# A change to a kernel

A Trainium2 kernel in raw Bass. Each change is traced through the code before it is run; then its result is given, and at the end why.

## The inputs

From the reference program:

~~~python
kernel_name = 'mk_gps_d1_gnn_r8_19b7ab'
~~~

The reference program's inputs, by name, type and shape:

~~~text
x: float32 [2500, 256]
src: int32 [42500]
dst: int32 [42500]
edge_attr_18: float32 [42500, 18]
edge_attr_256: float32 [42500, 256]
edge_attr_54: float32 [42500, 54]
L0_gnn_w_f1a: float32 [54, 64]
L0_gnn_w_f1b: float32 [64, 256]
L0_gnn_w_f2a: float32 [18, 64]
L0_gnn_w_f2b: float32 [64, 256]
L0_gnn_c1_wl: float32 [256, 256]
L0_gnn_c1_bl: float32 [256]
L0_gnn_c1_wr: float32 [256, 256]
L0_gnn_c2_wl: float32 [256, 256]
L0_gnn_c2_bl: float32 [256]
L0_gnn_c2_wr: float32 [256, 256]
L0_gnn_lin1_w: float32 [256, 256]
L0_gnn_lin1_b: float32 [256]
L0_gnn_lin2_w: float32 [256, 256]
L0_gnn_lin2_b: float32 [256]
L0_gnn_cat_w: float32 [512, 256]
L0_gnn_cat_b: float32 [256]
L0_gnn_gn_w: float32 [256]
L0_gnn_gn_b: float32 [256]
L0_gnn_gn_ms: float32 [256]
L0_mix_wq: float32 [256, 256]
L0_mix_bq: float32 [256]
L0_mix_wk: float32 [256, 256]
L0_mix_bk: float32 [256]
L0_mix_wv: float32 [256, 256]
L0_mix_bv: float32 [256]
L0_mix_wo: float32 [256, 256]
L0_mix_bo: float32 [256]
L0_ffn_W_gat: float32 [256, 16]
L0_ffn_att_src: float32 [4, 4]
L0_ffn_att_dst: float32 [4, 4]
L0_ffn_b_gat: float32 [16]
L0_ffn_ln_gamma: float32 [16]
L0_ffn_ln_beta: float32 [16]
L0_ffn_W1: float32 [4, 256, 512]
L0_ffn_b1: float32 [4, 512]
L0_ffn_W2: float32 [4, 512, 256]
L0_ffn_b2: float32 [4, 256]
L0_ffn_edge_index: int32 [2, 131072]
~~~

## The kernel

This version passes the check below. Parts that the changes do not touch are left out, as marked.

~~~python
from contextlib import ExitStack
import numpy as np
import concourse.bass as bass
from concourse import mybir
ALU = mybir.AluOpType
ACT = mybir.ActivationFunctionType
F32 = mybir.dt.float32
BF16 = mybir.dt.bfloat16
I32 = mybir.dt.int32
F22 = mybir.dt.float32r
AX = mybir.AxisListType.X
RMAX = bass.bass_isa.ReduceOp.max
P = 128
N = 2500
C = 256
NB = 125
T = N // NB
NW = 500
NC = N // NW
BW = NW // NB
E1 = 42500
CT = 7
CH = P * CT
NCH = 48
WIN = 64
NWIN = NCH
DEPTH = 3
KV = 4
# ... lines 29 to 41 left out
DH = N // DW
# ... lines 43 to 56 left out
        self.eng, self.sem, self.base, self.k = eng, sem, 0, 0
    def did(self, ins):
        ins.then_inc(self.sem, 1)
        self.k += 1
# ... lines 61 to 67 left out
def build(nc, x, src, dst, ea54, ea256, edges, wf1aT, wf1b, wlrT, lin, catw, vecs,
          wkv, bkv, wq, wo, wgat, atts, attd, bgat, lng, lnb,
          w1, b1, w2, b2, out):
    with ExitStack() as ctx:
        def sb(name, shape, dt=F32):
            return ctx.enter_context(nc.sbuf_tensor(name, shape, dt))
        def sem(name):
            return ctx.enter_context(nc.semaphore(name))
        psum = ctx.enter_context(nc.psum_tensor("psum", [P, 8, 512], F32))
        bank = [psum[:, i, :] for i in range(8)]
        xn_rows_d = nc.dram_tensor("xn_rows", [N, C], F32).ap()
        source_rows_d = nc.dram_tensor("source_rows", [N, TS], F32).ap()
        dest_rows_d = nc.dram_tensor("dest_rows", [N, TD], F32).ap()
        counts_d = nc.dram_tensor("counts", [RB, RB], F32).ap()
        segment_maxima_d = nc.dram_tensor("segment_maxima", [N, HEADS], F32).ap()
        x_rows = sb("x_rows", [P, T, C])
        xT = sb("xT", [P, 2, N])
        ident = sb("ident", [P, P])
        iota = sb("iota", [P, DW])
        hmask = sb("hmask", [P, P])
        both = sb("both_windows", [P, WIN])
        stats = sb("stats", [P, T, 6])
        mv = sb("mv", [P, T, 2])
        sd = sb("sd", [P, T])
        rs = sb("rs", [P, T])
# ... lines 93 to 104 stand in the diff
        cellf = sb("cellf", [P, 8])
        celli = sb("celli", [P, 8], I32)
        basei = sb("basei", [1, NWIN], I32)
        basef = sb("basef", [1, NWIN])
        nrel = sb("nrel", [P, NCH, CT])
        nrel_w = nrel[:, :, :]
        second_feature = sb("second_feature", [P, NW])
        digit_pairs = sb("digit_pairs", [P, RB, 2], BF16)
        cnt_upper = sb("cnt_upper", [P, CCOLS], BF16)
# ... lines 114 to 121 stand in the diff
        wsum = [shared[:, 4 * P * i:4 * P * i + 4 * P] for i in range(2)]
        fraw = shared[:, 8 * P:8 * P + 2 * FT * P]
        feat = [fraw[:, FT * P * i:FT * P * i + FT * P].rearrange("p (t e) -> p t e", t=FT) for i in range(2)]
        parts = sb("parts", [P, 2 * CH], F22)
        wf = sb("filter_weights", [P, C])
# ... lines 127 to 129 left out
        LOW = 20608
        low = sb("low", [P, LOW])
        HIGH = 13440
        high = sb("high", [P, HIGH])
        def cut(buf, off, *shape, dt=None):
            n = int(np.prod(shape))
            v = buf[:, off:off + n]
            if dt is not None:
                v = v.bitcast(dt)
                if dt == BF16:
                    shape = shape[:-1] + (shape[-1] * 2,)
            if len(shape) == 1:
                return v
            names = "abcd"[:len(shape)]
            return v.rearrange(f"p ({' '.join(names)}) -> p {' '.join(names)}",
                               **{c: s for c, s in zip(names[1:], shape[1:])})
        HTW = N + WIN
        hT = cut(low, 0, 4, HTW)
        o = 4 * HTW
        mixT = cut(low, o, 2, N); o += 2 * N
        folded = cut(low, o, 4, 2, C); o += 4 * 2 * C
        cat_s = cut(low, o, 4, C); o += 4 * C
        wo_s = cut(low, o, 2, C); o += 2 * C
        wq_s = cut(low, o, 2, C); o += 2 * C
# ... lines 154 to 165 stand in the diff
        wf1 = cnt_lower[:, 0:2 * (54 + C)].bitcast(F32)
        Y = cut(low, 0, T, NEXP, C)
        max_table = cut(low, 0, N, HEADS)
        max_table_flat = cut(low, 0, N * HEADS)
        max_reduced = cut(low, N * HEADS, N * HEADS)
        max_candidate = cut(low, N * HEADS, N)
        niota = cut(low, N * HEADS + N, N)
        o = 0
        msgs = [cut(high, o + i * CT * 2 * C, CT, 2 * C) for i in range(DEPTH)]; o += DEPTH * CT * 2 * C
# ... lines 175 to 180 stand in the diff
        o = 4096
        HT = cut(high, o, 2, N)
        rows2 = cut(high, o, T, C); o += T * C
        L = cut(high, o, 4, NW); o += 4 * NW
        KEYS = HIGH - EC
        assert o <= KEYS
# ... lines 187 to 189 left out
        assert o <= HIGH, o
# ... lines 191 to 214 left out
        assert GATS <= KEYS
# ... lines 216 to 227 left out
        assert o <= 4096 + T * C, o
        o = GATS
        zeros = cut(high, o, DW); o += DW
        assert o <= HIGH, o
# ... lines 232 to 241 left out
        t1 = cut(high, o, T); o += T
        t2 = cut(high, o, T); o += T
        assert o <= 2048
        def col(i, mm):
# ... lines 246 to 252 stand in the diff
        vector_steps_second_half = sem("vector_steps_second_half")
        waits_passed = sem("waits_passed")
        scalar_steps = sem("scalar_steps")
        folds_multiplied = sem("folds_multiplied")
        folds_copied = sem("folds_copied")
        stats_ready = sem("stats_ready")
        deviation_ready = sem("deviation_ready")
        rows_normalised = sem("rows_normalised")
        rows_stored = sem("rows_stored")
        rows_transposed = sem("rows_transposed")
# ... lines 263 to 273 stand in the diff
        normaliser_taken = sem("normaliser_taken")
        normaliser_inverted = sem("normaliser_inverted")
        attention_normalised = sem("attention_normalised")
        mix_taken = sem("mix_taken")
# ... lines 278 to 357 left out
        @block.sync
        def _(sp):
            for g in range(NC):
                for b in ROWS:
# ... lines 362 to 377 stand in the diff
                    sp.dma_start(xn_v[b, BW * g:BW * g + BW, :], rows_n[b, BW * g:BW * g + BW, :]).then_inc(rows_stored, 16)
            for j in range(AHEAD):
# ... lines 380 to 386 stand in the diff
                        q = p * NCH + i * IDX + j
                        c = i * IDX + j
                        sp.wait_ge(filters_multiplied, q * 2 + 2)
                        ft = ea54[bass.ds(c, 1)].rearrange("o f t p -> (o f) t p")
# ... lines 391 to 398 left out
                        sp.dma_start(gate[j % DEPTH], ea256[bass.ds(c, 1)].rearrange("o p (t c) -> (o p) t c", t=CT)
# ... lines 400 to 431 left out
            sp.dma_start(last[:, 0:TS], source_rows_d[N - 1, :].partition_broadcast(P)).then_inc(last_source_loaded, 16)
# ... lines 433 to 441 left out
            for g in range(NC):
                sp.wait_ge(rows_finished, g + 1)
                for b in ROWS:
                    sp.dma_start(out_v[b, BW * g:BW * g + BW, :], x_rows[b, BW * g:BW * g + BW, :]).then_inc(output_stored, 16)
            sp.wait_ge(output_stored, 32 * NC)
        @block.gpsimd
        def _(pool):
# ... lines 449 to 458 left out
            pool.wait_ge(rows_stored, 32 * NC)
            pool.wait_ge(window_bases_ready, 1)
            npass = pool.value_load(celli[0:1, 0:1], min_val=1, max_val=N // WIN + 1)
            with pool.Fori(0, npass) as p:
                with pool.Fori(0, NCH // IDX) as i:
                    for j in range(IDX):
                        pool.wait_ge(indices_loaded[j], (p * (NCH // IDX) + i) * 16 + 16)
                        pool.wait_ge(messages_summed, p * NCH + i * IDX + (j + 1))
                        pool.sem_inc(waits_passed, 1)
                        for t in range(CT):
# ... lines 469 to 478 left out
            with pool.If(wide):
                pool.wait_ge(tables_stored, 32)
                with pool.Fori(0, EC) as c:
                    pool.wait_ge(slow_sources_ready, c + 1)
                    pool.sem_inc(waits_passed, 1)
# ... lines 484 to 489 left out
            def gathers(r, b):
                pool.wait_ge(round_indices_ready, r + 1)
                pool.sem_inc(waits_passed, 1)
# ... lines 493 to 501 left out
            with pool.Fori(0, NC) as n:
                for h in range(2):
                    pool.wait_ge(last_expert_taken, n * 2 + (h + 1))
                    v = Y[0:NB, bass.ds(n * BW + 2 * h, 2), NEXP - 1, :]
# ... lines 506 to 508 left out
        def _(pe):
            pe.wait_ge(constants_made, 1)
            def turn_rows(rows, g, ready, used, banks):
                pe.wait_ge(rows_normalised, ready + BW * (g + 1))
                for k in range(2):
                    u = used + 2 * g + k
                    if 2 * g + k >= len(banks):
                        pe.wait_ge(transposes_copied, u - len(banks) + 1)
                    for b in range(BW):
                        ins = pe.transpose(banks[(2 * g + k) % len(banks)][:, NB * b:NB * b + NB],
                                           rows[0:NB, BW * g + b, P * k:P * k + P], ident[0:NB, 0:NB])
                    ins.then_inc(rows_transposed, 1)
# ... lines 521 to 562 stand in the diff
                if k == 0:
                    pe.wait_ge(mix_taken, m * 2 + 2)
                elif k in (1, 2):
                    pe.wait_ge(q_feature_ready, m * 2 + k)
                elif k in (3, 5):
# ... lines 568 to 572 left out
                if k < 2:
                    for kk in range(2):
                        ins = pe.matmul(bank[7][:, 0:NW], wq_s[:, kk, P * k:P * k + P], xT[:, kk, NW * n:NW * n + NW],
                                        start=(kk == 0), stop=(kk == 1))
                elif k < 6:
                    c = k // 2 - 1
                    ins = pe.matmul(bank[7][:, 0:NW], kvbd[:, c, 1 - k % 2, :], q_feature[c], start=True, stop=True)
                else:
                    mm = k - 6
                    for kk in range(2):
# ... lines 583 to 589 stand in the diff
            def filters(q, use, j):
                pe.wait_ge(features_loaded[j % 2], use * 32 + 32)
                for h, tiles in enumerate((((0, 0, 0), (2, 64, 0), (1, 0, 1), (3, 64, 1)),
                                           ((4, 0, 3), (5, 64, 2), (6, 64, 3)))):
                    pe.wait_ge(messages_ready, q * 2 + (h + 1))
                    for t, r, slot in tiles:
                        s = t + h
                        ins = pe.matmul(bank[2 + s // 2][:, C * (s % 2):C * (s % 2) + C],
                                        feat[j % 2][r:r + 54, slot, :], wf[r:r + 54, :], start=True, stop=True)
                    ins.then_inc(filters_multiplied, 1)
            def sums(q, j):
                pe.wait_ge(window_copied, q + 1)
                pe.wait_ge(windows_selected, q + 1)
                for h, tiles in enumerate((range(0, 4), range(4, CT))):
                    pe.wait_ge(messages_ready, q * 2 + (h + 3))
                    for t in tiles:
                        g = slice(WIN * (t % 2), WIN * (t % 2) + WIN)
                        ins = pe.matmul(bank[j % 2][g, :], sel[j % 2][:, t, :], msgs[j % DEPTH][:, t, :],
                                        start=(t < 2), stop=(t >= CT - 2), skip_group_check=True)
                ins.then_inc(messages_summed, 1)
            def turn_window(v, w):
                pe.wait_ge(window_copied, v + 3)
                pe.wait_ge(window_added, v + 2)
                for f in range(4):
                    ins = pe.matmul(bank[6][:, WIN * f:WIN * f + WIN], wsum[w % 2][:, P * f:P * f + P], both[:, :],
# ... lines 615 to 626 left out
            with pe.Fori(0, NC) as n:
                for u in range(4):
                    pe.wait_ge(dense_biased, n * 4 + (u + 1))
                    for k in range(2):
                        pe.matmul(bank[u][:, 0:NW], folded[:, u - u % 2 + 1, k, P * (u % 2):P * (u % 2) + P],
                                  xT[:, k, bass.ds(n * NW, NW)], start=(k == 0), stop=False)
                pe.wait_ge(window_added, npass * NWIN + 2)
                pe.sem_inc(waits_passed, 1)
                for u in range(4):
                    for k in range(2):
                        ins = pe.matmul(bank[u][:, 0:NW], folded[:, u - u % 2, k, P * (u % 2):P * (u % 2) + P],
# ... lines 638 to 640 left out
                for k in range(4):
                    pe.wait_ge(dense_leaky, n * 4 + (k + 1))
                    for mm in range(2):
                        ins = pe.matmul(bank[4 + mm][:, 0:NW], cat_s[:, k, P * mm:P * mm + P], L[:, k, :],
# ... lines 645 to 647 left out
            def turn_back(g):
                pe.wait_ge(sum_by_feature_ready, g + 1)
                for t in range(BW * g, BW * g + BW):
# ... lines 651 to 656 left out
            def table(g):
                pe.wait_ge(transposes_copied, 2 * NC + 2 * g + 2)
                for t in range(BW * g, BW * g + BW):
                    for k in range(2):
                        ins = pe.matmul(bank[4][0:NB, 24 * t:24 * t + 24], xT[:, k, NB * t:NB * t + NB], wg[:, k, :],
# ... lines 662 to 695 left out
            def hidden(e, n, r, h):
                for mm in range(HM):
                    pe.wait_ge(hidden_ready, r * 8 + (h * 4 + mm + 1))
                    for k in range(2):
                        ins = pe.matmul(bank[mm][:, 0:HALF],
                                        W1s[e % 2][:, k, P * mm:P * mm + P],
                                        xT[:, k, bass.ds(n * NW + h * HALF, HALF)],
# ... lines 703 to 740 left out
            for b in range(BW):
# ... lines 742 to 751 left out
        def _(act):
            act.sem_inc(messages_ready, 2)
            act.sem_inc(filters_multiplied, 4)
            act.sem_inc(messages_summed, DEPTH)
            act.sem_inc(window_copied, 2)
            act.sem_inc(window_added, 2)
            act.sem_inc(window_transposed, 2)
            act.sem_inc(outer_summed, 2)
            act.sem_inc(counts_summed, 2)
            act.sem_inc(expert_taken, 2)
            act.sem_inc(expert_multiplied, 2)
            act.sem_inc(hidden_ready, 4)
            act.sem_inc(dense_biased, 4)
            act.sem_inc(cat_taken, 2)
            act.sem_inc(cat_multiplied, 2)
            act.sem_inc(windows_moved, 1)
            act.sem_inc(attention_normalised, 2)
            act.sem_inc(mix_taken, 2)
            act.sem_inc(normaliser_taken, 2)
            def deviation(k, g):
                b = slice(BW * g, BW * g + BW)
                act.wait_ge(stats_ready, NC * k + g + 1)
                act.activation(sd[0:NB, b], mv[0:NB, b, 1], ACT.Sqrt, bias=epsc[0:NB, :]).then_inc(deviation_ready, 1)
            def turned(g, used, banks):
                for k in range(2):
                    act.wait_ge(rows_transposed, used + 2 * g + k + 1)
                    act.copy(xT[:, k, NW * g:NW * g + NW],
                             banks[(2 * g + k) % len(banks)][:, 0:NW]).then_inc(transposes_copied, 1)
            deviation(0, 0)
            for g in range(NC):
# ... lines 782 to 798 stand in the diff
                if k in (3, 5):
                    return
                act.wait_ge(mixer_multiplied, p * MIXER + (i + 1))
                if k < 2:
# ... lines 803 to 812 left out
            npass = act.value_load(celli[0:1, 0:1], min_val=1, max_val=N // WIN + 1)
            def select(p, c, j):
                q = p * NCH + c
                act.wait_ge(messages_summed, q + 2)
                for t in range(CT):
                    ins = act.activation(sel[j][:, t, :], iota[:, 0:WIN], ACT.Abs,
# ... lines 819 to 822 left out
            def square(p, c, d):
                q = p * NCH + c
                for h, ts in enumerate((slice(0, 4), slice(4, CT))):
                    act.wait_ge(first_messages_ready, q * 2 + (h + 1))
                    act.activation(gate[d][:, ts, :], gate[d][:, ts, :], ACT.Square).then_inc(gates_squared, 1)
            def copy_window(p, w, b):
                act.wait_ge(messages_summed, p * NCH + (w + 1 + DEPTH))
                act.wait_ge(window_transposed, p * NWIN + (w + 1))
                act.copy(wsum[b], bank[b]).then_inc(window_copied, 1)
# ... lines 832 to 846 left out
            with act.Fori(0, NC) as n:
                act.wait_ge(cat_multiplied, n * 2 + 2)
                for u in range(4):
                    act.wait_ge(dense_multiplied, n * 4 + (u + 1))
                    act.activation(L[:, u, :], bank[u][:, 0:NW], ACT.Identity,
                                   bias=fbias[:, u:u + 1]).then_inc(dense_biased, 1)
                for mm in range(2):
                    act.wait_ge(cat_multiplied, n * 2 + (mm + 3))
                    act.activation(HT[:, mm, bass.ds(n * NW, NW)], bank[4 + mm][:, 0:NW], ACT.Identity,
                                   bias=col(CCAT, mm)).then_inc(cat_taken, 1)
            act.wait_ge(graphnorm_steps, 1)
            act.activation(cols[:, 2 * CVAR:2 * CVAR + 2], cols[:, 2 * CVAR:2 * CVAR + 2], ACT.Sqrt,
                           bias=epsc[:, :]).then_inc(graphnorm_root, 1)
            act.wait_ge(graphnorm_coefficients, 1)
            for g in range(NC):
                for mm in range(2):
                    v = HT[:, mm, NW * g:NW * g + NW]
                    ins = act.activation(v, v, ACT.Identity, bias=col(CBB, mm), scale=col(CA, mm))
# ... lines 865 to 873 left out
            def gelus(e, r, h):
                act.wait_ge(expert_multiplied, r * 2 + (h + 1))
                for mm in range(HM):
                    act.wait_ge(hidden_multiplied, r * 8 + (h * 4 + mm + 1))
                    act.activation(hid[h][:, mm, :], bank[mm][:, 0:HALF],
                                   ACT.Gelu, bias=b1c[:, e * HM + mm:e * HM + mm + 1]).then_inc(hidden_ready, 1)
# ... lines 880 to 890 left out
            def last_results(n):
                for h in range(2):
                    act.wait_ge(expert_multiplied, 2 * (ROUNDS + n) + h + 3)
                    act.copy(Y[0:NB, n * BW + 2 * h:n * BW + 2 * h + 2, NEXP - 1, :],
# ... lines 895 to 904 left out
            act.copy(vsum[0:DH * TS, :], bank[6][0:DH * TS, 0:DW]).then_inc(value_sums_copied, 1)
# ... lines 906 to 917 left out
        def _(dve):
            st = Steps(dve, vector_steps)
            TT, TS1, STT = dve.tensor_tensor, dve.tensor_scalar, dve.scalar_tensor_tensor
            st.did(dve.memset(epsc[:, :], EPS))
# ... lines 922 to 928 stand in the diff
            dve.wait_ge(constants_made, 3)
            TT(both[:, :], ident[:, 0:WIN], ident[:, WIN:2 * WIN], ALU.add).then_inc(constants_made, 1)
            def measure_windows():
                dve.wait_ge(destinations_loaded, 16)
# ... lines 933 to 937 left out
            def measure(rows, g):
                for t in range(BW * g, BW * g + BW):
                    st.did(dve.bn_stats(stats[0:NB, t, :], rows[0:NB, t, :]))
                st.settle()
                for t in range(BW * g, BW * g + BW):
                    ins = dve.bn_aggr(mv[0:NB, t, :], stats[0:NB, t, :])
                ins.then_inc(stats_ready, 1)
            def normalise(rows, out_rows, k, g):
                b = slice(BW * g, BW * g + BW)
                dve.wait_ge(deviation_ready, NC * k + g + 1)
                st.then(dve.reciprocal(rs[0:NB, b], sd[0:NB, b]))
                for t in range(BW * g, BW * g + BW):
                    TS1(out_rows[0:NB, t, :], rows[0:NB, t, :], mv[0:NB, t, 0:1], rs[0:NB, t:t + 1],
                        ALU.subtract, ALU.mult).then_inc(rows_normalised, 1)
            for g in range(NC):
                dve.wait_ge(x_loaded[g], 32)
                measure(x_rows, g)
                if g:
                    normalise(x_rows, rows_n, 0, g - 1)
            normalise(x_rows, rows_n, 0, NC - 1)
            def place_windows():
                dve.wait_ge(reduced_over_partitions, 1)
                st.did(TT(nrel_w, nrel_w, over(ared[:, 0:NWIN], P, NWIN, CT), ALU.add))
# ... lines 961 to 963 left out
                st.then(TS1(celli[:, 1:2], celli[:, 0:1], WIN.bit_length() - 1, None, ALU.arith_shift_right))
                st.did(TS1(celli[:, 0:1], celli[:, 1:2], 1.0, None, ALU.add))
                st.did(TS1(nrel[:, :, :], nrel[:, :, :], -1.0, None, ALU.mult))
                st.did(TS1(basef[:, :], ared[0:1, 0:NWIN], -1.0, None, ALU.mult))
                st.settle()
                dve.tensor_copy(basei[:, :], basef[:, :]).then_inc(window_bases_ready, 1)
            dve.wait_ge(weights_loaded[0], 16 * 2)
            def key_map(t):
# ... lines 972 to 1005 stand in the diff
                if k < 2:
                    dve.wait_ge(q_exponent, m * 2 + (k + 1))
                    STT(q_feature[k], q_feature[k], 1.0, bank[7][:, 0:NW], ALU.min, ALU.add).then_inc(q_feature_ready, 1)
                elif k in (2, 4):
# ... lines 1010 to 1017 left out
            npass = dve.value_load(celli[0:1, 0:1], min_val=1, max_val=N // WIN + 1)
            v0 = st.base + st.k
            halves = (slice(0, 4), slice(4, CT))
            banks = (psum[:, 2:4, :].rearrange("p b (t c) -> p (b t) c", c=C),
                     psum[:, 4:6, :].rearrange("p b (t c) -> p (b t) c", c=C)[:, 1:CT - 3, :])
            def chunk(p, c, use, j):
                d, q = j % DEPTH, p * NCH + c
                dve.wait_ge(gate_loaded[d], use * 16)
                dve.wait_ge(sources_gathered[d], use * (16 * CT))
# ... lines 1027 to 1035 left out
            def add_window(p, c, w):
# ... lines 1037 to 1039 left out
                dve.sem_inc(waits_passed, 1)
                at = dve.value_load(basei[0:1, bass.ds(c, 1)], min_val=0, max_val=N)
                TT(hT[:, :, bass.ds(at, WIN)], hT[:, :, bass.ds(at, WIN)],
                   bank[6][:, 0:4 * WIN].rearrange("p (f w) -> p f w", f=4), ALU.add).then_inc(window_added, 1)
            U3 = NCH // DEPTH
            with dve.Fori(0, npass) as p:
# ... lines 1046 to 1054 left out
                st.did(TS1(nrel[:, :, :], nrel[:, :, :], float(WIN), None, ALU.add))
                st.then(TS1(basef[:, :], basef[:, :], float(WIN), float(N), ALU.add, ALU.min))
# ... lines 1057 to 1062 left out
            st.did(dve.memset(shared[:, :], 0.0))
            st.then(TS1(emask, edst, float(N), None, ALU.is_lt))
            A, B = cnt_a[:, 0:EC], cnt_b[:, 0:EC]
            st.then(STT(A, esrc, float(N - 1), emask, ALU.is_ge, ALU.mult))
            st.did(TT(emask, emask, A, ALU.subtract))
            st.then(STT(ekey, edst, 4096.0, esrc, ALU.mult, ALU.add))
            st.did(STT(ekey, ekey, 1.0, emask, ALU.add, ALU.mult))
            dve.tensor_reduce(small[:, 0:1], emask, AX, ALU.add).then_inc(windows_measured, 1)
            st.then(STT(B, edst, 1.0, A, ALU.add, ALU.mult))
            dve.sem_inc(windows_measured, 1)
            st.then(TS1(cnt_a, cnt_b, -0.5, 1.0 / RB, ALU.add, ALU.mult))
            st.then(TS1(cnt_a, cnt_a, -0.5, MAGIC, ALU.add, ALU.add))
            st.then(TS1(cnt_a, cnt_a, -MAGIC, None, ALU.add))
            st.then(STT(cnt_b, cnt_a, -float(RB), cnt_b, ALU.mult, ALU.add))
            st.did(dve.tensor_copy(cnt_upper[:, :], cnt_a))
            st.then(TS1(cnt_lower[:, :], cnt_b, -1.0, None, ALU.add))
            dve.wait_ge(reduced_over_partitions, 2)
            S0 = 8 * SORTED
            st.did(TS1(cellf[:, 1:2], ared[:, 0:1], 1.0 / 8, -(S0 - 7.5) / 8 - 0.5, ALU.mult, ALU.add))
            st.then(TS1(cellf[:, 2:3], ared[:, 0:1], 1.0 / G, -(G * ROUNDS - G + 0.5) / G - 0.5, ALU.mult, ALU.add))
            st.then(TS1(cellf[:, 1:3], cellf[:, 1:3], MAGIC, None, ALU.add))
            st.then(TS1(cellf[:, 1:3], cellf[:, 1:3], -MAGIC, 1.0, ALU.add, ALU.max))
            st.then(dve.tensor_copy(celli[:, 1:3], cellf[:, 1:3]))
            dve.sem_inc(waits_passed, 1)
            srem = dve.value_load(celli[0:1, 1:2], min_val=1, max_val=EC // 8 - SORTED)
            v0 = v0 + st.k
            def sort_step(st, s):
                st.did(dve.max(srt[:, :], ekey))
                st.settle()
                dve.sem_inc(waits_passed, 1)
                st.did(dve.match_replace(ekey, srt[:, :], ekey, 0.0))
                st.then(dve.tensor_copy(kbuf[:, bass.ds(s * 8, 8)], srt[:, :]))
                dve.sem_inc(waits_passed, 1)
            def leaky(n):
                for u in range(4):
                    dve.wait_ge(dense_biased, n * 4 + (u + 5))
                    STT(L[:, u, :], L[:, u, :], 0.1, L[:, u, :], ALU.mult, ALU.max).then_inc(dense_leaky, 1)
            def measure_features(n):
                dve.wait_ge(cat_taken, n * 2 + 4)
                for mm in range(2):
                    st.did(dve.bn_stats(gstat[:, mm, bass.ds(n, 1), :].rearrange("p o s -> p (o s)"),
                                        HT[:, mm, bass.ds(n * NW, NW)]))
# ... lines 1105 to 1117 left out
            dve.sem_inc(waits_passed, 1)
            for mm in range(2):
                st.did(dve.bn_aggr(gmv[:, mm, :], gstat[:, mm, :, :]))
            st.settle()
            st.then(STT(cols[:, 2 * CMU:2 * CMU + 2], gmv[:, :, 0], -1.0, cols[:, 2 * CGM:2 * CGM + 2],
                        ALU.mult, ALU.mult))
            st.then(TT(cols[:, 2 * CA:2 * CA + 2], gmv[:, :, 0], cols[:, 2 * CMU:2 * CMU + 2], ALU.add))
            st.then(TT(cols[:, 2 * CA:2 * CA + 2], cols[:, 2 * CA:2 * CA + 2], cols[:, 2 * CA:2 * CA + 2], ALU.mult))
            TT(cols[:, 2 * CVAR:2 * CVAR + 2], gmv[:, :, 1], cols[:, 2 * CA:2 * CA + 2], ALU.add).then_inc(graphnorm_steps, 1)
            dve.wait_ge(graphnorm_steps, 1)
            dve.wait_ge(graphnorm_root, 1)
            st.then(dve.reciprocal(cols[:, 2 * CA:2 * CA + 2], cols[:, 2 * CVAR:2 * CVAR + 2]))
            st.then(TT(cols[:, 2 * CA:2 * CA + 2], cols[:, 2 * CA:2 * CA + 2], cols[:, 2 * CGW:2 * CGW + 2], ALU.mult))
            st.then(TT(cols[:, 2 * CBB:2 * CBB + 2], cols[:, 2 * CA:2 * CA + 2], cols[:, 2 * CMU:2 * CMU + 2], ALU.mult))
            TT(cols[:, 2 * CBB:2 * CBB + 2], cols[:, 2 * CBB:2 * CBB + 2], cols[:, 2 * CGB:2 * CGB + 2],
# ... lines 1133 to 1150 left out
            for g in range(NC):
                for t in range(BW * g, BW * g + BW):
                    dve.wait_ge(sum_transposed, t + 1)
                    TT(x_rows[0:NB, t, :], bank[t % 4][0:NB, 0:C], x_rows[0:NB, t, :], ALU.add).then_inc(sum_rows_ready, 1)
                dve.wait_ge(sum_rows_ready, BW * (g + 1))
# ... lines 1156 to 1168 left out
            dve.sem_inc(waits_passed, 1)
# ... lines 1170 to 1176 left out
            TS1(logit_ends[0:NB, 4:8], logit_ends[0:NB, 4:8], -1.0, None, ALU.mult).then_inc(logits_reduced, 1)
# ... lines 1178 to 1183 left out
            st.then(TS1(cellf[:, 3:4], cellf[:, 3:4], SAFE, None, ALU.is_gt))
            dve.tensor_copy(celli[:, 3:4], cellf[:, 3:4]).then_inc(span_compared, 1)
            dve.wait_ge(span_compared, 1)
            dve.sem_inc(waits_passed, 1)
            wide = dve.value_load(celli[0:1, 3:4], min_val=0, max_val=1)
            with dve.If(wide):
# ... lines 1190 to 1193 left out
                for b in range(1, -(-N // P)):
                    w = min(P, N - P * b)
                    slow_steps.did(TS1(niota[:, P * b:P * b + w], iota[:, 0:w], float(P * b), None, ALU.add))
                dve.wait_ge(slow_edges_loaded, 32)
                slow_steps.settle()
                with dve.Fori(0, EC) as c:
                    slow_steps.restart(c * (4 + 2 * HEADS) + (1 + -(-N // P)))
# ... lines 1201 to 1203 left out
                    slow_steps.then(TS1(srel[:, 0:1], srel[:, 0:1], float(N - 1), None, ALU.min))
# ... lines 1205 to 1207 left out
                    for h in range(HEADS):
                        slow_steps.then(TS1(max_candidate, niota, sdf, srel[:, h:h + 1], ALU.is_equal, ALU.mult))
                        slow_steps.then(TT(max_table[:, :, h], max_table[:, :, h], max_candidate, ALU.max))
                dve.sem_inc(slow_maxima_by_partition, 1)
                dve.wait_ge(slow_maxima_loaded, 16)
                slow_steps.restart(EC * (4 + 2 * HEADS) + (1 + -(-N // P)))
# ... lines 1214 to 1216 left out
            STT(td[0:NB, :, 4:8], td[0:NB, :, 4:8], 0.2, td[0:NB, :, 4:8], ALU.mult, ALU.max).then_inc(tables_ready, 1)
            dve.wait_ge(tables_ready, 2)
            rem = dve.value_load(celli[0:1, 2:3], min_val=1, max_val=(EC - G * ROUNDS) // G + 1)
            def prepare(r, b):
                index_b, digits_b = index[b], digits[b]
                st.then(TS1(key_int, kbuf[:, bass.ds(r * G, G)], -1.0, None, ALU.add))
                st.did(TS1(index_b[:, 0], key_int, 4095, None, ALU.bitwise_and))
                st.then(TS1(dest_int, key_int, 12, None, ALU.arith_shift_right))
                st.did(TS1(index_b[:, 0], index_b[:, 0], float(N - 1), None, ALU.min))
                st.did(TS1(digits_b[:, 0], dest_int, 0.5, 1.0 / DW, ALU.add, ALU.mult))
                st.then(TS1(index_b[:, 1], dest_int, 0.0, None, ALU.max))
                st.then(TS1(digits_b[:, 0], digits_b[:, 0], -0.5, MAGIC, ALU.add, ALU.add))
                st.then(TS1(digits_b[:, 0], digits_b[:, 0], -MAGIC, None, ALU.add))
                STT(digits_b[:, 1], digits_b[:, 0], -float(DW), dest_int, ALU.mult, ALU.add).then_inc(round_indices_ready, 1)
# ... lines 1231 to 1330 left out
            TS1(scores[R, :, 0], t2[R], 1.0 / HE, None, ALU.mult).then_inc(last_arguments, 1)
# ... lines 1332 to 1406 left out
~~~

## The check

Each version is built for the chip and then run in the instruction-level simulator with its race detector on. The run must end, and the outputs must be finite and agree with the reference within bounds. A version can fail by a data race, a semaphore race, a deadlock, NaN or inf, wrong values, a read of memory that it has not written, or a refusal by the build. The simulator fills memory that was never written with NaN and refuses most reads of bytes that still belong to an earlier tile. The race detector takes semaphore waits and drains, with what follows from them, as order. Queue order serves between TensorE's matmuls and transposes, except in the row-tile case below; on another engine it does not order a compute instruction's write after an earlier compute instruction's read, whatever the distance. It also counts as data races, when nothing orders them, two engines on one PSUM bank and 32-partition quadrant, reads included; two matmuls from different row tiles of one tiling mode into one bank and quadrant; and two Pool instructions in which different Q7 cores both read or both write the same 16 partitions, the cores being counted from each operand's start partition. A wait on an engine's compute instruction covers its earlier compute instructions. Most reads of SBUF or PSUM bytes last written under another tensor's name are refused, padding included.

## Change 1, to the kernel above

~~~diff
--- before.py
+++ after.py
@@ -93,12 +93,14 @@
         epsc = sb("epsc", [P, 1])
         tinyc = sb("tinyc", [P, 1])
         onec = sb("onec", [P, 1])
+        vone = sb("vone", [P, 1])
         gstat = sb("gstat", [P, 2, NC, 6])
         gmv = sb("gmv", [P, 2, 2])
         NCOL = 14
         cols = sb("cols", [P, 2 * NCOL])
         b1c = sb("b1c", [P, NEXP * HM])
         fbias = sb("fbias", [P, 4])
+        key_total = sb("key_total", [P, 2])
         srt = sb("srt", [P, 8])
         small = sb("small", [P, 2 * NWIN])
         ared = sb("ared", [P, 2 * NWIN])
@@ -114,8 +116,6 @@
         cnt_lower = sb("cnt_lower", [P, CCOLS], BF16)
         srci = sb("srci", [P, IDX, CT], I32)
         shared = sb("shared", [P, KCAP + 2 * CCOLS])
-        wlr = shared[:, 0:2048].rearrange("p (w k n) -> p w k n", w=4, k=2)
-        linw = shared[:, 2048:3072].rearrange("p (b k n) -> p b k n", b=2, k=2)
         kbuf = shared[:, 0:KCAP]
         cnt_a = shared[:, KCAP:KCAP + CCOLS]
         cnt_b = shared[:, KCAP + CCOLS:KCAP + 2 * CCOLS]
@@ -154,12 +154,17 @@
         assert o <= LOW
         rows_n = cut(low, 0, T, C)
         m = T * C
+        assert m <= 4 * HTW
+        m = 4 * HTW
         wkv_s = cut(low, m, 2, 512); m += 1024
         bkv_s = cut(low, m, 512); m += 512
         kraw = cut(low, m, KV, C); m += KV * C
         kexp = cut(low, m, KV, C); m += KV * C
-        vrow = cut(low, m, KV, 2, P + 1); m += KV * 2 * (P + 1)
-        assert m <= 4 * HTW
+        key_sum = cut(low, m, C); m += C
+        linw = cut(low, m, 2, 2, C); m += 4 * C
+        assert m <= 4 * HTW + 2 * N
+        row_sums = cut(shared, 0, 2, C)
+        kv_biased = cut(shared, 2 * C, P)
         q_feature = [cnt_lower[:, 0:2 * NW].bitcast(F32), second_feature[:, :]]
         att = cut(shared, 16 * P, 2, NW)
         kvbd = cnt_upper[:, 0:8 * P].bitcast(F32).rearrange("p (c k n) -> p c k n", c=2, k=2)
@@ -175,6 +180,7 @@
         gath = [m[:, :, 0:C] for m in msgs]
         gate = [m[:, :, C:2 * C] for m in msgs]
         sel = [cut(high, o + i * CT * WIN, CT, WIN) for i in range(2)]; o += 2 * CT * WIN
+        wlr = [cut(high, o + 2 * C * w, 2, C) for w in range(3)] + [cut(shared, 16 * P, 2, C)]; o += 6 * C
         assert o <= HIGH, o
         W1s = [cut(high, i * 2048, 2, HID) for i in range(2)]
         W2s = [cut(high, i * 2048 + 1024, HM, C) for i in range(2)]
@@ -246,7 +252,7 @@
             return cols[:, 2 * i + mm:2 * i + mm + 1]
         (CBL1, CBL2, CLB1, CLB2, CCAT, CGW, CGB, CGM, CBQ, CBO, CMU, CA, CBB, CVAR) = range(NCOL)
         x_loaded = [sem(f"x_loaded{g}") for g in range(NC)]
-        weights_loaded = [sem(f"weights_loaded{i}") for i in range(3)]
+        weights_loaded = [sem(f"weights_loaded{i}") for i in range(4)]
         constants_made = sem("constants_made")
         pool_steps = sem("pool_steps")
         vector_steps = sem("vector_steps")
@@ -263,11 +269,17 @@
         transposes_copied = sem("transposes_copied")
         kv_multiplied = sem("kv_multiplied")
         kv_taken = sem("kv_taken")
-        k_biased = sem("k_biased")
         k_exponent = sem("k_exponent")
         k_feature_ready = sem("k_feature_ready")
         kv_summed = sem("kv_summed")
-        kv_masked = sem("kv_masked")
+        keys_summed = sem("keys_summed")
+        key_sums_taken = sem("key_sums_taken")
+        row_sums_copied = sem("row_sums_copied")
+        values_applied = sem("values_applied")
+        kv_scaled = sem("kv_scaled")
+        biases_folded = sem("biases_folded")
+        filter_folded = sem("filter_folded")
+        filter_copied = sem("filter_copied")
         mixer_multiplied = sem("mixer_multiplied")
         q_exponent = sem("q_exponent")
         q_feature_ready = sem("q_feature_ready")
@@ -362,16 +374,18 @@
                     sp.dma_start(x_rows[b, BW * g:BW * g + BW, :], x_v[b, BW * g:BW * g + BW, :]).then_inc(x_loaded[g], 16)
             sp.dma_start(wkv_s, wkv.rearrange("(k p) n -> p k n", p=P)).then_inc(weights_loaded[0], 16)
             sp.dma_start(bkv_s, bkv.partition_broadcast(P)).then_inc(weights_loaded[0], 16)
-            sp.dma_start(cols[:, 0:2 * CMU], vecs).then_inc(weights_loaded[1], 16)
-            sp.dma_start(wq_s, wq.rearrange("(k p) n -> p k n", p=P)).then_inc(weights_loaded[1], 16)
-            sp.dma_start(wo_s, wo.rearrange("(k p) n -> p k n", p=P)).then_inc(weights_loaded[1], 16)
+            sp.dma_start(wf1[0:64, 0:54], wf1aT).then_inc(weights_loaded[1], 16)
+            sp.dma_start(wf1[0:64, 54:54 + C], wf1b).then_inc(weights_loaded[1], 16)
             sp.dma_start(nrel[:, :, :].bitcast(I32), dst.rearrange("c p t -> p c t")).then_inc(destinations_loaded, 16)
-            sp.dma_start(wlr, wlrT.rearrange("w (k p) n -> p w k n", p=P)).then_inc(weights_loaded[2], 16)
+            sp.dma_start(cols[:, 0:2 * CMU], vecs).then_inc(weights_loaded[2], 16)
+            sp.dma_start(high[:, 3 * CT * 2 * C + 2 * CT * WIN:][:, 0:6 * C].rearrange("p (w k n) -> p w k n", w=3, k=2),
+                         wlrT[0:3].rearrange("w (k p) n -> p w k n", p=P)).then_inc(weights_loaded[2], 16)
+            sp.dma_start(wlr[3], wlrT[3].rearrange("(k p) n -> p k n", p=P)).then_inc(weights_loaded[2], 16)
             sp.dma_start(linw, lin.rearrange("b (k p) n -> p b k n", p=P)).then_inc(weights_loaded[2], 16)
-            sp.dma_start(wf1[0:64, 0:54], wf1aT).then_inc(weights_loaded[2], 16)
-            sp.dma_start(wf1[0:64, 54:54 + C], wf1b).then_inc(weights_loaded[2], 16)
-            sp.dma_start(cat_s, catw.rearrange("(k p) n -> p k n", p=P)).then_inc(weights_loaded[2], 16)
-            sp.dma_start(b1c[:, :], b1).then_inc(weights_loaded[2], 16)
+            sp.dma_start(wq_s, wq.rearrange("(k p) n -> p k n", p=P)).then_inc(weights_loaded[3], 16)
+            sp.dma_start(wo_s, wo.rearrange("(k p) n -> p k n", p=P)).then_inc(weights_loaded[3], 16)
+            sp.dma_start(cat_s, catw.rearrange("(k p) n -> p k n", p=P)).then_inc(weights_loaded[3], 16)
+            sp.dma_start(b1c[:, :], b1).then_inc(weights_loaded[3], 16)
             for g in range(NC):
                 sp.wait_ge(rows_normalised, BW * (g + 1))
                 for b in ROWS:
@@ -380,7 +394,6 @@
                 sp.dma_start(srci[:, j, :], src[j]).then_inc(indices_loaded[j], 16)
             sp.wait_ge(window_bases_ready, 1)
             npass = sp.value_load(celli[0:1, 0:1], min_val=1, max_val=N // WIN + 1)
-            sp.wait_ge(folds_multiplied, 3)
             with sp.Fori(0, npass) as p:
                 with sp.Fori(0, NCH // IDX) as i:
                     for j in range(IDX):
@@ -521,42 +534,59 @@
             for g in range(NC):
                 turn_rows(rows_n, g, 0, 0, bank[0:4])
             pe.wait_ge(weights_loaded[0], 16 * 2)
+            pe.wait_ge(weights_loaded[1], 16 * 2)
+            pe.matmul(bank[4][0:54, 0:C], wf1[0:64, 0:54], wf1[0:64, 54:54 + C],
+                      start=True, stop=True).then_inc(filter_folded, 1)
             def kv_sum(t):
                 pe.wait_ge(k_feature_ready, t + 1)
                 for c in range(2):
-                    ins = pe.matmul(bank[6 + c][:, 0:P + 1], kexp[0:NB, t % KV, P * c:P * c + P],
-                                    vrow[0:NB, t % KV, c, :], start=(t == 0), stop=(t == T - 1))
+                    ins = pe.matmul(bank[6 + c][:, 0:C], rows_n[0:NB, t, P * c:P * c + P], kexp[0:NB, t % KV, :],
+                                    start=(t == 0), stop=(t == T - 1))
                 ins.then_inc(kv_summed, 1)
             for t in range(T):
                 pe.wait_ge(transposes_copied, 2 * NC if t >= 2 else 2)
+                if t == 0:
+                    pe.wait_ge(filter_copied, 1)
                 if t >= KV:
                     pe.wait_ge(kv_taken, t - KV + 1)
                 for k in range(2):
-                    ins = pe.matmul(bank[(4, 5, 2, 3)[t % KV]][0:NB, :], xT[:, k, NB * t:NB * t + NB], wkv_s[:, k, :],
+                    ins = pe.matmul(bank[(4, 5, 2, 3)[t % KV]][0:NB, 0:C], xT[:, k, NB * t:NB * t + NB], wkv_s[:, k, 0:C],
                                     start=(k == 0), stop=(k == 1))
                 ins.then_inc(kv_multiplied, 1)
                 if t >= 2:
                     kv_sum(t - 2)
             kv_sum(T - 2)
             kv_sum(T - 1)
-            pe.wait_ge(weights_loaded[1], 16 * 3)
-            pe.wait_ge(weights_loaded[2], 16 * 6)
+            pe.wait_ge(weights_loaded[2], 16 * 4)
             pe.wait_ge(kv_taken, T)
-            pe.matmul(bank[0][0:54, 0:C], wf1[0:64, 0:54], wf1[0:64, 54:54 + C],
-                      start=True, stop=True).then_inc(folds_multiplied, 1)
-            for w in range(4):
+            def fold(w, b):
                 for mm in range(2):
                     for k in range(2):
-                        ins = pe.matmul(bank[1 + w][:, C * mm:C * mm + C], wlr[:, w, k, P * mm:P * mm + P],
+                        ins = pe.matmul(bank[b][:, C * mm:C * mm + C], wlr[w][:, k, P * mm:P * mm + P],
                                         linw[:, w // 2, k, :], start=(k == 0), stop=(k == 1))
-            ins.then_inc(folds_multiplied, 1)
+                ins.then_inc(folds_multiplied, 1)
+            fold(0, 0)
+            fold(1, 1)
+            pe.wait_ge(keys_summed, T)
+            for c in range(2):
+                ins = pe.matmul(bank[5][:, c:c + 1], key_sum[0:NB, P * c:P * c + P], vone[0:NB, :], start=True, stop=True)
             for b in range(2):
                 for mm in range(2):
                     for k in range(2):
-                        ins = pe.matmul(bank[5][:, 2 * b + mm:2 * b + mm + 1], linw[:, b, k, P * mm:P * mm + P],
+                        ins = pe.matmul(bank[5][:, 2 + 2 * b + mm:3 + 2 * b + mm], linw[:, b, k, P * mm:P * mm + P],
                                         col(CBL1 + b, k), start=(k == 0), stop=(k == 1))
             ins.then_inc(folds_multiplied, 1)
-            pe.wait_ge(folds_copied, 3)
+            pe.wait_ge(row_sums_copied, 1)
+            for c in range(2):
+                for k in range(2):
+                    ins = pe.matmul(bank[4][:, P * c:P * c + P], row_sums[:, k, P * c:P * c + P],
+                                    wkv_s[:, k, C + P * c:C + P * c + P], start=(k == 0), stop=(k == 1))
+            ins.then_inc(values_applied, 1)
+            fold(2, 6)
+            fold(3, 7)
+            pe.wait_ge(weights_loaded[3], 16 * 4)
+            pe.wait_ge(folds_copied, 4)
+            pe.wait_ge(biases_folded, 1)
             def mixer(p, i):
                 n, k = divmod(i, 8)
                 m = p * NC + n
@@ -583,7 +613,7 @@
                         ins = pe.matmul(bank[7][:, 0:NW], wo_s[:, kk, P * mm:P * mm + P], att[:, kk, :],
                                         start=(kk == 0), stop=(kk == 1))
                 ins.then_inc(mixer_multiplied, 1)
-            pe.wait_ge(kv_masked, 1)
+            pe.wait_ge(key_sums_taken, 2)
             pe.wait_ge(constants_made, 4)
             pe.wait_ge(window_bases_ready, 1)
             npass = pe.value_load(celli[0:1, 0:1], min_val=1, max_val=N // WIN + 1)
@@ -782,17 +812,22 @@
                 if g + 1 < NC:
                     deviation(0, g + 1)
                 turned(g, 0, bank[0:4])
+            act.wait_ge(filter_folded, 1)
+            act.copy(wf[0:54, :], bank[4][0:54, 0:C])
+            act.copy(wf[64:118, :], bank[4][0:54, 0:C]).then_inc(filter_copied, 1)
             for t in range(T):
-                act.wait_ge(k_biased, t + 1)
+                act.wait_ge(kv_taken, t + 1)
                 act.activation(kexp[0:NB, t % KV, :], kraw[0:NB, t % KV, :], ACT.Exp)
                 act.activation(kraw[0:NB, t % KV, :], kraw[0:NB, t % KV, :], ACT.Relu).then_inc(k_exponent, 1)
-            act.wait_ge(folds_multiplied, 1)
-            act.copy(wf[0:54, :], bank[0][0:54, 0:C])
-            act.copy(wf[64:118, :], bank[0][0:54, 0:C]).then_inc(folds_copied, 1)
-            act.wait_ge(folds_multiplied, 3)
-            for w in range(4):
-                ins = act.copy(folded[:, w, :, :].rearrange("p a b -> p (a b)"), bank[1 + w])
-            ins.then_inc(folds_copied, 1)
+            def copy_fold(w, b):
+                act.wait_ge(folds_multiplied, w + (1 if w < 2 else 2))
+                act.copy(folded[:, w, :, :].rearrange("p a b -> p (a b)"), bank[b]).then_inc(folds_copied, 1)
+            act.wait_ge(kv_summed, T)
+            for c in range(2):
+                ins = act.copy(row_sums[:, c, :], bank[6 + c][:, 0:C])
+            ins.then_inc(row_sums_copied, 1)
+            for w, b in ((0, 0), (1, 1), (2, 6), (3, 7)):
+                copy_fold(w, b)
             def mixer(p, i):
                 n, k = divmod(i, 8)
                 m = p * NC + n
@@ -922,7 +957,7 @@
             st.did(dve.memset(tinyc[:, :], 1e-6))
             st.did(dve.memset(onec[:, :], 1.0))
             st.did(dve.memset(hmask[:, :], 0.0))
-            st.did(dve.memset(vrow[:, :, :, P:P + 1], 1.0))
+            st.did(dve.memset(vone[:, :], 1.0))
             st.settle()
             for g in range(4):
                 st.did(dve.memset(hmask[32 * g:32 * g + 32, 32 * g:32 * g + 32], 1.0))
@@ -972,34 +1007,45 @@
                 dve.wait_ge(k_exponent, t + 1)
                 STT(kexp[0:NB, t % KV, :], kexp[0:NB, t % KV, :], 1.0, kraw[0:NB, t % KV, :],
                     ALU.min, ALU.add).then_inc(k_feature_ready, 1)
+                dve.wait_ge(k_feature_ready, t + 1)
+                if t:
+                    dve.wait_ge(keys_summed, t)
+                    TT(key_sum[0:NB, :], key_sum[0:NB, :], kexp[0:NB, t % KV, :], ALU.add).then_inc(keys_summed, 1)
+                else:
+                    dve.tensor_copy(key_sum[0:NB, :], kexp[0:NB, 0, :]).then_inc(keys_summed, 1)
             for t in range(T):
                 dve.wait_ge(kv_multiplied, t + 1)
                 if t >= KV:
                     dve.wait_ge(kv_summed, t - KV + 1)
                 i = (4, 5, 2, 3)[t % KV]
-                TT(kraw[0:NB, t % KV, :], bank[i][0:NB, 0:C], bkv_s[0:NB, 0:C], ALU.add).then_inc(k_biased, 1)
-                TT(vrow[0:NB, t % KV, :, 0:P], bank[i][0:NB, C:2 * C].rearrange("p (c n) -> p c n", c=2),
-                   bkv_s[0:NB, C:2 * C].rearrange("p (c n) -> p c n", c=2), ALU.add).then_inc(kv_taken, 1)
+                TT(kraw[0:NB, t % KV, :], bank[i][0:NB, 0:C], bkv_s[0:NB, 0:C], ALU.add).then_inc(kv_taken, 1)
                 if t >= 1:
                     key_map(t - 1)
                 if t == 6:
                     measure_windows()
                 if t == 10:
                     place_windows()
-                if t == 12:
-                    dve.wait_ge(rows_stored, 32 * NC)
                 if 12 <= t < 17:
-                    st.did(dve.memset(low[:, BW * C * (t - 12):BW * C * (t - 12) + BW * C], 0.0))
+                    o = T * C + (4 * HTW - T * C) // 5 * (t - 12)
+                    st.did(dve.memset(low[:, o:4 * HTW if t == 16 else o + (4 * HTW - T * C) // 5], 0.0))
             key_map(T - 1)
             dve.wait_ge(kv_summed, T)
+            dve.wait_ge(rows_stored, 32 * NC)
+            st.did(dve.memset(low[:, 0:T * C], 0.0))
+            dve.wait_ge(folds_multiplied, 3)
+            TT(fbias[:, :], bank[5][:, 2:6], cols[:, 2 * CLB1:2 * CLB1 + 4], ALU.add)
+            dve.tensor_copy(key_total[:, :], bank[5][:, 0:2]).then_inc(biases_folded, 1)
+            dve.wait_ge(values_applied, 1)
             st.settle()
+            dve.wait_ge(biases_folded, 1)
             for c in range(2):
-                st.did(TT(kvbd[:, c, 0, :], bank[6 + c][:, 0:P], hmask[:, :], ALU.mult))
-                ins = TS1(kvbd[:, c, 1, :], hmask[:, :], bank[6 + c][:, P:P + 1], None, ALU.mult)
-            ins.then_inc(kv_masked, 1)
-            dve.wait_ge(folds_multiplied, 3)
-            TT(fbias[:, :], bank[5][:, 0:4], cols[:, 2 * CLB1:2 * CLB1 + 4], ALU.add).then_inc(folds_copied, 1)
-            st.did(dve.memset(low[:, T * C:4 * HTW], 0.0))
+                dve.wait_ge(key_sums_taken, c)
+                STT(kv_biased, bkv_s[:, C + P * c:C + P * c + P], key_total[:, c:c + 1], bank[4][:, P * c:P * c + P],
+                    ALU.mult, ALU.add).then_inc(kv_scaled, 1)
+                dve.wait_ge(kv_scaled, c + 1)
+                TT(kvbd[:, c, 0, :], kv_biased, hmask[:, :], ALU.mult)
+                ins = TS1(kvbd[:, c, 1, :], hmask[:, :], key_total[:, c:c + 1], None, ALU.mult)
+                ins.then_inc(key_sums_taken, 1)
             def mixer(p, i):
                 n, k = divmod(i, 8)
                 m = p * NC + n
~~~

### Trace

1. Hunks in order.
- New tiles `vone` [P,1] and `key_total` [P,2]. `wlr` and `linw` leave `shared`.
- In `low`, `wkv_s`, `bkv_s`, `kraw`, `kexp`, `key_sum`, `linw` now start at 4*HTW. `row_sums` and `kv_biased` sit in `shared`. `vrow` is gone.
- `wlr[0..2]` go in `high` after `sel`, `wlr[3]` in `shared` at 2048.
- Semaphores: `weights_loaded` has four members; `k_biased` and `kv_masked` are removed; eight are added.
- SP: loads regrouped; the wait on `folds_multiplied` 3 is removed.
- PE: filter fold moves to bank 4; `kv_sum` becomes X^T·phi(K) in banks 6 and 7; folds use banks 0, 1, 6, 7; bank 5 holds key totals and biases; bank 4 holds the value product.
- ACT: filter copy moves early; `row_sums` and per-fold copies are added.
- DVE: `key_sum` accumulation, split memsets of `low`, new `kvbd` computation.

2. Layout of `low`. HTW = 2564, so 4*HTW = 10256. `wkv_s` ends at 11280, `bkv_s` 11792, `kraw` 12816, `kexp` 13840, `key_sum` 14096, `linw` 15120. The bound is 10256 + 5000 = 15256, where `folded` begins. All of it aliases `mixT`. Could a mixer write hit live weights? Mixer matmuls follow `pe.wait_ge(key_sums_taken, 2)`. That count follows the DVE reads of `bkv_s`, and PE's reads of `linw`, `wkv_s`, `key_sum` precede them in its queue. ACT's printed mixer waits on `mixer_multiplied`. The lines writing `mixT` are left out, but the data depends on those matmuls.

3. Layout of `high`. `msgs` take 3*7*512 = 10752, `sel` 896 more, so `wlr` starts at 11648 and ends at 13184, below 13440. The DMA slice starts at 3*CT*2*C + 2*CT*WIN = 11648, the same bytes, in w,k,n order. `ekey`'s region near HIGH-EC may overlap, but the printed `ekey` write comes after the passes. The edge loads are not printed.

4. Layout of `shared`. `row_sums` 0..512, `kv_biased` 512..640, `feat` 1024..2048 (slots reach 3 and `att` starts at 16*P, so FT = 4), `wlr[3]` 2048..2560. The removed SP wait protected `wlr` from feature loads. `feat` now overlaps no live weight. `wsum` copies wait on `messages_summed` beyond the initial 3, after PE has read `row_sums`; PE's wait for `key_sums_taken` 2 covers `kv_biased`. `att` overwrites `wlr[3]` only after mixer products, behind fold(3).

5. DMA counts. [1] has two loads, wait 32. [2] has vecs, three wlr, one wlr, lin: four, wait 64. [3] has wq, wo, cat, b1: four, wait 64. Each wait needs the full sum, matching the Trainium skill's DMA completion rule. DVE reads `cols` after `folds_multiplied` 3, which follows PE's wait for [2].

6. Filter fold. PE writes bank 4 while transposes use 0..3. ACT waits `filter_folded`, copies twice, increments `filter_copied`. PE waits for it at t=0 before reusing bank 4. The same wait orders `wf` for `filters`. No cycle: ACT's preceding `turned` calls need only transposes already queued on PE.

7. Loop over t. At t=0 DVE writes `kraw` slot 0 and makes `kv_taken` 1; ACT makes kexp. At t=1 `key_map(0)` waits `k_exponent` 1, forms the feature, waits `k_feature_ready` 1, copies to `key_sum`, count 1. `key_map(1)` waits `keys_summed` 1 before the in-place add. Can ACT overwrite `kexp` slot 0 at t=4 before DVE's new read? ACT waits `kv_taken` 5, incremented by a DVE instruction after `key_map(3)`, and a wait covers that engine's earlier instructions. PE's read of slot 0 is covered by DVE's `kv_summed` 1 wait before that increment. At t=19 DVE waits `kv_summed` 16, and `key_map(19)` ends with `keys_summed` 20.

8. Memsets of `low`. Step is 5136//5 = 1027: t=12 covers 5120..6147, t=16 covers 9228..10256. These bytes hold neither `rows_n` (0..5120) nor weights. The memset of 0..5120 waits `kv_summed` T and `rows_stored` 32*NC, closing PE's new reads and the store DMAs. `st.settle()` follows before any window add.

9. Fold counts and banks. PE increments: fold0→1, fold1→2, bank 5 group→3, fold2→4, fold3→5. ACT waits 1, 2, 4, 5; DVE waits 3. Banks 6 and 7 are rewritten only after `row_sums_copied`, which follows ACT's reads. Banks 0 and 1 were drained through `transposes_copied` 2*NC. Bank 5's last kv user was t=17, covered by `kv_taken` T. In bank 5 each group closes before the next starts, so clearing written bits loses no partial sum. PE waits `folds_copied` 4 before window or mixer use.

10. Bank 4 for values. t=16 was its last kv user, taken. DVE reads it after `values_applied`; PE filters rewrite it only after `key_sums_taken` 2. DVE's bank 5 read is over by `biases_folded`, which PE waits for.

11. Deadlock? PE needs `keys_summed` 20 from DVE, then `row_sums_copied` from ACT, which needs only `kv_summed` 20. DVE needs `folds_multiplied` 3, issued before PE's row-sum wait, then `values_applied`. ACT's copies of folds 2 and 3 wait on PE, which by then does not wait on ACT until `folds_copied`. No loop.

12. Algebra. Banks 6+c hold [x feature in chunk c, key feature]. With `row_sums[:, k, P*c:...]` stationary and `wkv_s[:, k, C+P*c:...]` moving, bank 4 gets sum of phi(K)^T·X·Wv for chunk c. `STT` adds `bkv_s * key_total`, with keys on partitions and values along the row. That equals phi(K)^T(XWv+b). `key_total` column c is `key_sum^T · vone`, replacing the ones column. `xT` is a plain copy of transposed `rows_n`, so both use the same X. All values are fp32.

13. DVE tail. `tensor_copy(key_total)` increments `biases_folded`, covering the `fbias` add, and DVE waits 1 before using the scalar. For c=0, `kv_scaled` 1 precedes the mask product; for c=1, `key_sums_taken` 1 precedes rewriting `kv_biased`. Operands are legal: one PSUM tensor in the STT, and every SBUF start is partition 0. `vone` is written long before PE reads it, covered by `keys_summed`. The new tiles hold three floats per partition.

14. No fault follows from the printed lines. The riskiest new access is ACT's rewrite of a `kexp` slot against the added DVE read, closed by `act.wait_ge(kv_taken, t + 1)`. Next is the early feature load after the dropped SP wait, closed by disjoint byte ranges. The remaining doubt lies in hidden users of the top of `high`. The forecast is a pass.

Verdict before the run: it passes the check (chance of passing: 83 in 100).

### Result

The version passed the check. It also gave the right result on a Trainium2 chip.

## Why change 1 passed

A near version failed with a semaphore race:

~~~text
SemaphoreRace: DVE (I-7448) waits for semaphore $116 folds_copied >= 1, which can be met by Activation (I-5335) (incremented it to 1) and also by DVE (I-7444) (incremented it to 3): on hardware the wait may pass after either.
~~~

From that version to this one:

~~~diff
--- before.py
+++ after.py
@@ -278,7 +278,7 @@
         values_applied = sem("values_applied")
         kv_scaled = sem("kv_scaled")
+        biases_folded = sem("biases_folded")
         filter_folded = sem("filter_folded")
         filter_copied = sem("filter_copied")
-        kv_masked = sem("kv_masked")
         mixer_multiplied = sem("mixer_multiplied")
         q_exponent = sem("q_exponent")
@@ -395,5 +395,4 @@
             sp.wait_ge(window_bases_ready, 1)
             npass = sp.value_load(celli[0:1, 0:1], min_val=1, max_val=N // WIN + 1)
-            sp.wait_ge(filter_folded, 1)
             with sp.Fori(0, npass) as p:
                 with sp.Fori(0, NCH // IDX) as i:
@@ -587,5 +586,6 @@
             fold(3, 7)
             pe.wait_ge(weights_loaded[3], 16 * 4)
-            pe.wait_ge(folds_copied, 5)
+            pe.wait_ge(folds_copied, 4)
+            pe.wait_ge(biases_folded, 1)
             def mixer(p, i):
                 n, k = divmod(i, 8)
@@ -614,5 +614,5 @@
                                         start=(kk == 0), stop=(kk == 1))
                 ins.then_inc(mixer_multiplied, 1)
-            pe.wait_ge(kv_masked, 1)
+            pe.wait_ge(key_sums_taken, 2)
             pe.wait_ge(constants_made, 4)
             pe.wait_ge(window_bases_ready, 1)
@@ -1035,8 +1035,8 @@
             dve.wait_ge(folds_multiplied, 3)
             TT(fbias[:, :], bank[5][:, 2:6], cols[:, 2 * CLB1:2 * CLB1 + 4], ALU.add)
-            dve.tensor_copy(key_total[:, :], bank[5][:, 0:2]).then_inc(folds_copied, 1)
+            dve.tensor_copy(key_total[:, :], bank[5][:, 0:2]).then_inc(biases_folded, 1)
             dve.wait_ge(values_applied, 1)
             st.settle()
-            dve.wait_ge(folds_copied, 1)
+            dve.wait_ge(biases_folded, 1)
             for c in range(2):
                 dve.wait_ge(key_sums_taken, c)
@@ -1047,5 +1047,4 @@
                 ins = TS1(kvbd[:, c, 1, :], hmask[:, :], key_total[:, c:c + 1], None, ALU.mult)
                 ins.then_inc(key_sums_taken, 1)
-            dve.sem_inc(kv_masked, 1)
             def mixer(p, i):
                 n, k = divmod(i, 8)
~~~

The easiest place to break is the DVE tail. `tensor_copy(key_total[:, :], bank[5][:, 0:2])` is followed by an STT that takes `key_total[:, c:c + 1]` as its per-partition scalar. The Trainium skill's VectorE page says queue order does not make that read safe: with nothing between, the scalar was read stale. The copy therefore increments `biases_folded`, and `dve.wait_ge(biases_folded, 1)` stands before the STT. No other printed instruction increments that semaphore, so the value 1 can only mean this copy.

The near version put this increment on `folds_copied`, which ACT's four `copy_fold` calls also raise. Its message names the result: the DVE wait for `folds_copied >= 1` can be met by Activation (incremented to 1) or by DVE (incremented to 3). After ACT's increment alone, nothing would show that `key_total` had landed. `values_applied` does not help, since PE's value product does not depend on that copy.

The rule behind the message, where every increment adds 1 as here, is that an increment which a wait did not count must be ordered after that wait or after the increments it counted. The kernel before the change also shared `folds_copied` between ACT and DVE, but its printed PE wait asked for 3, the full total, so every increment was needed. The near version's PE wait for 5 was likewise a full total; only the wait for 1 was ambiguous. Now PE waits for 4 from ACT and 1 from DVE separately.

The trace in hindsight. The forecast was right. Step 13 decided it: it ties `key_total` to `biases_folded` before the scalar read. Steps 9 and 11 keep the fold counts and the wait chain consistent. No step asks whether two engines could meet one wait, which was the near version's fault, so the separation of `folds_copied` from `biases_folded` was used but not tested.

Step 7 is false in "incremented by a DVE instruction after `key_map(3)`". `kv_taken` reaches 5 in trip t = 4, where the `kraw` add comes before `key_map(3)`, so it follows `key_map(2)`. The slot 0 read in `key_map(0)`, made in trip 1, is still covered.

Steps 2 and 3 left the `mixT` writes and the edge loads at the top of `high` to unseen lines; the pass reports no fault there.

To carry over. When a change adds a wait for a partial count on a semaphore that two engines increment, check which increments could reach that count; a wait for the full total is safe where a smaller one may not be. A [P,1] scalar made by the same VectorE engine needs a wait that cannot pass before its producer has completed, or an explicit drain.
